# A change to a kernel

A Trainium2 kernel in raw Bass. Each change is traced through the code before it is run; then its result is given, and at the end why.

## The inputs

From the reference program:

~~~python
kernel_name = 'mk_dlrm_tower_d1_rec_r8_d1d704'
~~~

The reference program's inputs, by name, type and shape:

~~~text
dense_ctx: float32 [1024, 16]
ids: int32 [1024, 39]
tbl_0: float32 [1250, 16]
tbl_1: float32 [12500, 16]
tbl_2: float32 [1250, 16]
tbl_3: float32 [12500, 16]
tbl_4: float32 [12500, 16]
tbl_5: float32 [12500, 16]
tbl_6: float32 [125000, 16]
tbl_7: float32 [1000, 16]
tbl_8: float32 [1250, 16]
tbl_9: float32 [12500, 16]
tbl_10: float32 [1000, 16]
tbl_11: float32 [1000, 16]
tbl_12: float32 [125000, 16]
tbl_13: float32 [1250, 16]
tbl_14: float32 [12500, 16]
tbl_15: float32 [125000, 16]
tbl_16: float32 [12500, 16]
tbl_17: float32 [1250, 16]
tbl_18: float32 [12500, 16]
tbl_19: float32 [1000, 16]
tbl_20: float32 [12500, 16]
tbl_21: float32 [1250, 16]
tbl_22: float32 [125000, 16]
tbl_23: float32 [1000, 16]
tbl_24: float32 [1250, 16]
tbl_25: float32 [125000, 16]
tbl_26: float32 [1250, 16]
tbl_27: float32 [12500, 16]
tbl_28: float32 [12500, 16]
tbl_29: float32 [125000, 16]
tbl_30: float32 [12500, 16]
tbl_31: float32 [12500, 16]
tbl_32: float32 [12500, 16]
tbl_33: float32 [1000, 16]
tbl_34: float32 [1250, 16]
tbl_35: float32 [1000, 16]
tbl_36: float32 [1250, 16]
tbl_37: float32 [1250, 16]
tbl_38: float32 [12500, 16]
W_top1: float32 [272, 512]
b_top1: float32 [512]
W_top2: float32 [512, 256]
b_top2: float32 [256]
W_top3: float32 [256, 1]
L0_rec_W1: float32 [128, 39, 39]
L0_rec_b1: float32 [128]
L0_rec_W2: float32 [128, 128, 39]
L0_rec_b2: float32 [128]
~~~

## The kernel

This version passes the check below. Parts that the changes do not touch are left out, as marked.

~~~python
import itertools
from contextlib import ExitStack
import numpy as np
import concourse.bass as bass
from concourse import mybir
from concourse.alu_op_type import AluOpType as ALU
ACT = mybir.ActivationFunctionType
F32 = mybir.dt.float32
F32R = mybir.dt.float32r
I32 = mybir.dt.int32
P = 128
B, M, D = 1024, 39, 16
S = 128
CTX = 16
F1, F2 = 512, 256
BT = 32
Q = P // BT
DT = D // Q
N = DT * P
TILES = B // BT
PAIRS = 2 * TILES
LOOKUPS = -(-M // Q)
LOOKED = 8
SOON = 4
SHIFTS = (M + 1) // 2
ZP = 15
K1 = P
C1 = -(-(SHIFTS * M - ZP) // K1)
SPLIT = (0, 1, 2, 3, 4, 5)
ZH, ZW, ZL = 2 * M, 96, 112
ONE_H, ONE_L = ZH + ZP, ZW + ZP
MB = 4
MA = 12
MD = M - MA
D_BANKS = -(-MD // MB)
A_BANKS = -(-MA // MB)
D_LAST = 5
ORDER = "DDADDADDAD"
EARLY = 1
LATE = 4
SLOTS = len(ORDER)
TILE_SLOTS = 2 * SLOTS
RING = 3
assert ORDER.count("D") == D_BANKS and ORDER.count("A") == A_BANKS
BK_ACC1, BK_T = 6, 7
STT_PER_PAIR = 2 * MD + 2
ACT_PER_PAIR = 2 * MA
ADDS_PER_PAIR = A_BANKS + 3
LAST_ADDS = 4
LOOKUPS_FIRST, LOOKUPS_NEXT = 3 * LOOKUPS, 5
FIRST_TILES = 2
GROUPS = ((0, 512), (512, 960), (960, 1024))
def fields(kind, j):
    if kind == "D":
        return range(MB * j, min(MB * j + MB, MD))
    if kind == "L":
        return range(MB * (D_LAST + j), min(MB * (D_LAST + j) + MB, MD))
    return range(MD + MB * j, min(MD + MB * j + MB, M))
def d_banks(p):
    return D_LAST if p == PAIRS - 1 else D_BANKS
# ... lines 61 to 76 left out
BANK_SLOTS = bank_order()
BANKS = [bank for banks in BANK_SLOTS for bank in banks]
NTH = {bank: n for n, bank in enumerate(BANKS)}
LAST_BANKS = [2 * (n % RING) + sub for n in range(len(BANKS) - 3, len(BANKS)) for sub in range(2)]
TAIL_1, TAIL_2, TAIL_3 = (BK_ACC1, *LAST_BANKS[0:3]), LAST_BANKS[3:5], LAST_BANKS[5]
def stt_count(p, j):
    return p * STT_PER_PAIR + 2 * sum(len(fields("D", k)) for k in range(j + 1)) + 2 * (j == d_banks(p) - 1)
def act_count(p, j):
    return p * ACT_PER_PAIR + 2 * sum(len(fields("A", k)) for k in range(j + 1))
def last_count(j):
    return PAIRS * ACT_PER_PAIR + 2 * sum(len(fields("L", k)) for k in range(j + 1))
def layer1_steps(p, s):
    slot = SLOTS * p + s
    if 2 * slot <= C1:
        return [(1, v) for v in (2 * slot, 2 * slot + 1) if v <= C1]
    for t in range(2, TILES):
        at = TILE_SLOTS * (t - 2)
        first, apart = (15, 1) if t == 2 else (at + 11, 2) if t < SOON else (at + 6, 3)
        v, rest = divmod(slot - first, apart)
        if rest == 0 and 0 <= v <= C1:
            return [(t, v)]
    return []
def is_split(t, v):
    return t >= SOON and v in SPLIT
def splits(t, v):
    return sum(is_split(u, w) for u in range(t + 1) for w in range(C1) if (u, w) <= (t, v))
def split_after(p, j):
    slots = [s for s, kind in enumerate(ORDER) if kind == "D"] + [SLOTS]
    return [at for s in range(slots[j], slots[j + 1]) for at in layer1_steps(p, s) if is_split(*at)]
PUT_DVE, PUT_ACT = (0, 1), (2, 3)
def split_pair(t):
    return 2 * t - 4 if t < SOON else 2 * t - 5
SPLIT_IN = {split_pair(t): t for t in range(2, TILES)}
def turn_step(p, s):
    t = SPLIT_IN.get(p - 1)
    return t if t is not None and s == (3 if t == 2 else 0 if t < SOON else 4) else None
def lookups(p):
    return 7 if p < 6 else 6
def high_slots(p):
    return (6, 7) if p == 0 else (0, 1) if SPLIT_IN[p] < SOON else (3, 6)
def sums_step(p, s):
    return p // 2 - 1 if p % 2 == 0 and p and s == 5 else None
MLP_AT = {}
for g, tile, at in ((0, 17, (0, 8, 11, 14, 20, 28, 34)), (1, 30, (8, 11, 14, 17, 20, 23, 27))):
    for s, step in zip(at, [(1, c) for c in range(F1 // P)] + [(2, c) for c in range(F2 // P)] + [(3, 0)]):
        MLP_AT[TILE_SLOTS * tile + s] = (g, *step)
def mlp_step(p, s):
    return MLP_AT.get(SLOTS * p + s)
# ... lines 125 to 137 left out
STAGED = staging_uses()
STAGING = list(STAGED)
MLP_STEPS = [use[1:] for use in STAGING if use[0] == "mlp"]
def cin_tower(nc, table, ids_first, ids, first_row, w1a, w1b, fold, w2, b2, sel, ident, rows_sum, wt1, wt1c, bt1, wt2, bt2, wt3, ctx_t, out):
    with ExitStack() as stack:
        def sb(name, shape, dt=F32):
            return stack.enter_context(nc.sbuf_tensor(name, shape, dt))
        def sem(name):
            return stack.enter_context(nc.semaphore(name))
        ps = stack.enter_context(nc.psum_tensor("ps", [P, 8, N], F32))
        ids_sb = sb("ids_sb", [P, TILES, LOOKUPS], I32)
        first_row_sb = sb("first_row_sb", [P, LOOKUPS], I32)
        rows = sb("rows", [P, TILES, LOOKUPS], I32)
        looked = sb("looked", [P, LOOKED, LOOKUPS, D])
        e = sb("e", [P, TILES, M, DT])
        prod = sb("prod", [P, LOOKED, ZP * DT])
        e_hl = sb("e_hl", [P, LOOKED, P, DT])
        x0t = sb("x0t", [P, 2, N], F32R)
        sel_st = sb("sel_st", [2 * M, C1, K1])
        sel_r = sb("sel_r", [2 * M, C1, K1], F32R)
        ident_sb = sb("ident_sb", [P, P])
        rows_sum_sb = sb("rows_sum_sb", [P, BT])
        w1_sb = sb("w1_sb", [K1, C1 + 1, S])
# ... lines 161 to 181 left out
        xu = sb("xu", [S, 2 * BT])
        p1 = sb("p1", [S, B])
        p2t = sb("p2t", [S, B])
        bt1_sb = sb("bt1_sb", [P, F1 // P])
        bt2_sb = sb("bt2_sb", [P, F2 // P])
        wt1_sb = sb("wt1_sb", [P, 2, F1])
        wt1c_sb = sb("wt1c_sb", [CTX, F1])
        wt2_sb = sb("wt2_sb", [P, F1 // P, F2])
        wt3_sb = sb("wt3_sb", [P, F2 // P])
        ctx_sb = sb("ctx_sb", [CTX, B])
        hid1 = w2_st[:, 0:F1 // P * N].rearrange("p (c n) -> p c n", n=N)
        hid2 = w2_st[:, F1 // P * N:(F1 + F2) // P * N].rearrange("p (c n) -> p c n", n=N)
        y_sb = w2_st[0:1, (F1 + F2) // P * N:(F1 + F2) // P * N + B]
        s_ids = sem("s_ids")
        s_ids_all = sem("s_ids_all")
        s_sel = sem("s_sel")
        s_w1 = sem("s_w1")
        s_w2a = sem("s_w2a")
        s_w2d = sem("s_w2d")
        s_const = sem("s_const")
        s_mlpw = sem("s_mlpw")
        s_rows = sem("s_rows")
        s_look = [sem(f"s_look{t}") for t in range(TILES)]
        s_put = [sem(f"s_put{t}") for t in range(FIRST_TILES, TILES)]
        s_put_act = sem("s_put_act")
        s_put_dve = sem("s_put_dve")
        s_eh = sem("s_eh")
        s_el = sem("s_el")
        s_el_first = sem("s_el_first")
# ... lines 211 to 216 left out
        s_full = sem("s_full")
# ... lines 218 to 236 left out
        s_fy = sem("s_fy")
        s_fsum = sem("s_fsum")
# ... lines 239 to 245 left out
        mlp_weights = ((wt1_sb[:], wt1), (wt1c_sb[:], wt1c), (wt2_sb[:], wt2), (wt3_sb[:], wt3), (bt1_sb[:], bt1),
                       (bt2_sb[:], bt2), (ctx_sb[:], ctx_t))
        def emb(p, sub, m):
            return e[:, p // 2, m, 2 * (p % 2) + sub:2 * (p % 2) + sub + 1]
        def put_in_place(t, k, q):
            return (e[q * BT:(q + 1) * BT, t, k:M:Q, :],
                    looked[k * BT:(k + 1) * BT, t % LOOKED, 0:len(range(k, M, Q)), q * DT:(q + 1) * DT])
        def wait_put(engine, t):
            if t < FIRST_TILES:
                engine.wait_ge(s_put_act, Q * len(PUT_ACT) * (t + 1))
                engine.wait_ge(s_put_dve, Q * len(PUT_DVE) * (t + 1))
            else:
                engine.wait_ge(s_put[t - FIRST_TILES], 16 * Q * Q)
        def multiplied_out(engine, t):
            wait_put(engine, t)
            if t >= LOOKED:
                engine.wait_ge(s_eh, 3 * (t - LOOKED + 1))
            x = [e[:, t, m:m + ZP, :].rearrange("p m d -> p (m d)") for m in (0, SHIFTS - 1)]
            engine.tensor_tensor(prod[:, t % LOOKED, :], *x, ALU.mult).then_inc(s_prod_first if t < FIRST_TILES else s_prod, 1)
        def low_parts(engine, t):
            done, hl = s_el_first if t < FIRST_TILES else s_el, e_hl[:, t % LOOKED, :, :].rearrange("p m d -> p (m d)")
            engine.wait_ge(s_eh, 3 * t + 1)
            engine.tensor_tensor(hl[:, M * DT:2 * M * DT], e[:, t, :, :].rearrange("p m d -> p (m d)"), hl[:, 0:M * DT],
                                 ALU.subtract).then_inc(done, 1)
            engine.wait_ge(s_eh, 3 * t + 2)
            engine.tensor_tensor(hl[:, ZL * DT:(ZL + ZP) * DT], prod[:, t % LOOKED, :], hl[:, ZH * DT:(ZH + ZP) * DT],
                                 ALU.subtract).then_inc(done, 1)
        def y_bank(n, sub, width):
            return ps[:, 2 * (n % RING) + sub, 0:width]
        def drained(n):
            kind, p, j = BANKS[n]
            if kind == "L":
                return s_fy, last_count(j)
            return (s_stt, stt_count(p, j)) if kind == "D" else (s_fy, act_count(p, j))
        P1_OPS = 4
        with nc.Block() as block:
            @block.sync
            def _(sp):
                sp.dma_start(ids_sb[:, 0:FIRST_TILES, :], ids_first).then_inc(s_ids, 16)
                sp.dma_start(first_row_sb[:], first_row).then_inc(s_ids, 16)
                for dst, src in ((w1_sb[:], w1a), (w1b_sb[:], w1b), (fold_sb[:], fold)):
                    sp.dma_start(dst, src).then_inc(s_w1, 16)
                sp.dma_start(sel_st[:], sel).then_inc(s_sel, 16)
                sp.dma_start(ids_sb[:, FIRST_TILES:TILES, :], ids).then_inc(s_ids_all, 16)
                for dst, src in constants:
                    sp.dma_start(dst, src).then_inc(s_const, 16)
                sp.dma_start(w2_st[:, MD * S:], w2[:, MD * S:]).then_inc(s_w2a, 16)
                sp.dma_start(w2_st[:, 0:MD * S], w2[:, 0:MD * S]).then_inc(s_w2d, 16)
                sp.wait_ge(s_look[0], 16 * LOOKUPS)
                for dst, src in mlp_weights:
                    sp.dma_start(dst, src).then_inc(s_mlpw, 16)
                for t in range(FIRST_TILES, TILES):
                    sp.wait_ge(s_look[t], 16 * LOOKUPS)
                    for k in range(Q):
                        for q in range(Q):
                            sp.dma_start(*put_in_place(t, k, q)).then_inc(s_put[t - FIRST_TILES], 16)
                sp.wait_ge(s_tail, 7)
                sp.dma_start(out, y_sb).then_inc(s_out, 16)
                sp.wait_ge(s_out, 16)
            @block.gpsimd
            def _(pool):
                def look_up(n):
                    t, j = divmod(n, LOOKUPS)
                    if j == 0 and t >= LOOKED:
                        wait_put(pool, t - LOOKED)
                    nc.gpsimd.indirect_dma_start(
                        looked[:, t % LOOKED, j, :], None, table, bass.IndirectOffsetOnAxis(rows[:, t, j:j + 1], 0)
                    ).then_inc(s_look[t], 16)
                def added(p, k, j, out, a, b):
                    pool.wait_ge(s_fy, act_count(p, j))
                    if k:
                        pool.wait_ge(s_fsum, ADDS_PER_PAIR * p + k)
                    nc.gpsimd.tensor_tensor(out, a, b, ALU.add).then_inc(s_fsum, 1)
                def first_fields(p):
                    f = fy[:, p % 2, :, 0, :]
                    added(p, 0, 0, f, f, b2_sb[:].rearrange("p (o s) -> p o s", o=1).to_broadcast([P, 2, S]))
                def middle_fields(p):
                    added(p, 1, 1, fy[:, p % 2, :, 0:4, :], fy[:, p % 2, :, 0:4, :], fy[:, p % 2, :, 4:8, :])
                def four_to_two(p, k, j, m):
                    added(p, k, j, fy[:, p % 2, :, m:m + 2, :], fy[:, p % 2, :, m:m + 2, :], fy[:, p % 2, :, m + 2:m + 4, :])
                def last_two(p):
                    added(p, 4, 2, fy[:, p % 2, :, 0:2, :], fy[:, p % 2, :, 0:2, :], fy[:, p % 2, :, 8:10, :])
                def whole_sum(p):
                    if p >= LATE + 2:
                        pool.wait_ge(s_stt, stt_count(p - 2, 0))
                    elif p >= 2:
                        pool.wait_ge(s_late, 2 * (p - 1))
                    added(p, 5, 2, fsum[:, p % 2, :, :], fy[:, p % 2, :, 0, :], fy[:, p % 2, :, 1, :])
                def last_sum():
                    p, h, n = PAIRS - 1, (PAIRS - 2) % 2, ADDS_PER_PAIR * PAIRS
                    pool.wait_ge(s_fy, last_count(0))
                    pool.wait_ge(s_fsum, n)
                    nc.gpsimd.tensor_tensor(fy[:, h, :, 0:2, :], fy[:, h, :, 0:2, :], fy[:, h, :, 2:4, :], ALU.add).then_inc(s_fsum, 1)
                    pool.wait_ge(s_fy, last_count(1))
                    pool.wait_ge(s_fsum, n + 1)
                    nc.gpsimd.tensor_tensor(fy[:, h, :, 0:2, :], fy[:, h, :, 0:2, :], fy[:, h, :, 4:6, :], ALU.add).then_inc(s_fsum, 1)
                    pool.wait_ge(s_fsum, n + 2)
                    nc.gpsimd.tensor_tensor(fy[:, h, :, 0, :], fy[:, h, :, 0, :], fy[:, h, :, 6, :], ALU.add).then_inc(s_fsum, 1)
                    pool.wait_ge(s_stt, stt_count(p - 1, 0))
                    pool.wait_ge(s_fsum, n + 3)
                    nc.gpsimd.tensor_tensor(fsum[:, h, :, :], fy[:, h, :, 0, :], fy[:, h, :, 1, :], ALU.add).then_inc(s_fsum, 1)
                def position_sum(t):
                    pool.wait_ge(s_x1, t + 1)
                    src, n = x1[:, t % 2, :], P1_OPS * t
                    for half, dst in ((2 * P, xs[:]), (P, xt[:]), (2 * BT, xu[:]), (BT, p1[:, t * BT:(t + 1) * BT])):
                        if n:
                            pool.wait_ge(s_p1, n)
                        nc.gpsimd.tensor_tensor(dst, src[:, 0:half], src[:, half:2 * half], ALU.add).then_inc(s_p1, 1)
                        src, n = dst, n + 1
                pool.wait_ge(s_rows, 1)
                for n in range(FIRST_TILES * LOOKUPS):
                    look_up(n)
                pool.wait_ge(s_rows, 2)
                for n in range(FIRST_TILES * LOOKUPS, LOOKUPS_FIRST):
                    look_up(n)
                pool.wait_ge(s_const, 16 * len(constants))
                first_fields(0)
                middle_fields(0)
# ... lines 364 to 372 left out
                for p in range(PAIRS):
# ... lines 374 to 377 left out
                    def look_ahead(count):
                        for k in itertools.islice(ahead, count):
                            look_up(k)
                    if mine_soon:
                        multiplied_out(nc.gpsimd, mine)
                    look_ahead(1)
                    if mine is not None and not mine_soon:
                        multiplied_out(nc.gpsimd, mine)
                    if then < PAIRS:
                        middle_fields(then)
                    look_ahead(1)
                    if mine_soon:
                        low_parts(nc.gpsimd, mine)
                    if then < PAIRS:
                        four_to_two(then, 2, 1, 0)
                    look_ahead(1)
                    if then < PAIRS:
                        four_to_two(then, 3, 2, 8)
# ... lines 396 to 403 left out
                    look_ahead(1)
                    if mine is not None and not mine_soon:
                        low_parts(nc.gpsimd, mine)
                    if p + 2 < PAIRS:
                        first_fields(p + 2)
                    look_ahead(lookups(p))
                last_sum()
            @block.scalar
            def _(act):
                def scaled_fields(p, j):
                    nth = NTH["A", p, j]
                    if j == 0 and p >= 2:
                        act.wait_ge(s_fsum, ADDS_PER_PAIR * (p - 1))
                    act.wait_ge(s_y, nth + 1)
                    for k, m in enumerate(fields("A", j)):
                        for sub in range(2):
                            nc.scalar.activation(fy[:, p % 2, sub, m - MD, :], ps[:, 2 * (nth % RING) + sub, k * S:(k + 1) * S],
                                                 ACT.Copy, scale=emb(p, sub, m)).then_inc(s_fy, 1)
                def last_scaled_fields(j):
                    p = PAIRS - 1
                    nth = NTH["L", p, j]
                    act.wait_ge(s_fsum, ADDS_PER_PAIR * p)
                    act.wait_ge(s_y, nth + 1)
                    for k, m in enumerate(fields("L", j)):
                        for sub in range(2):
                            nc.scalar.activation(fy[:, (p - 1) % 2, sub, m - MB * D_LAST, :],
                                                 ps[:, 2 * (nth % RING) + sub, k * S:(k + 1) * S],
                                                 ACT.Copy, scale=emb(p, sub, m)).then_inc(s_fy, 1)
                def turned(t):
                    act.wait_ge(s_full, STAGED["turn", t] + 1)
                    if t >= 2:
                        act.wait_ge(s_mm1, C1 * (t - 1))
                    nc.scalar.activation(x0t[:, t % 2, :], ps[:, BK_T, :], ACT.Copy).then_inc(s_x0t, 1)
                def square(t, v):
                    k = C1 * t + v
                    if t == 0:
                        act.wait_ge(s_rep0, v + 1)
                        src = ps[:, v, :]
                    else:
                        act.wait_ge(s_full, STAGED["expand", t, v] + 1)
                        src = ps[:, BK_T, :]
                    if k >= 2:
                        act.wait_ge(s_mm1, k - 1)
                    if is_split(t, v):
                        nc.scalar.activation(zh[:, k % 2, :], src, ACT.Square).then_inc(s_z1, 1)
                        nc.scalar.activation(src, src, ACT.Square).then_inc(s_sq, 1)
                    else:
                        nc.scalar.activation(z1[:, k % 2, :], src, ACT.Square).then_inc(s_z1, 1)
                def first_layer(t):
                    act.wait_ge(s_mm1, C1 * (t + 1))
                    if t >= 2:
                        act.wait_ge(s_y, NTH["D", 2 * (t - 2) + 1, D_BANKS - 1] + 1)
                    nc.scalar.activation(x1h[:, t % 2, :], ps[:, BK_ACC1, :], ACT.Relu).then_inc(s_x1h, 1)
                    if t >= 2:
                        act.wait_ge(s_p1, P1_OPS * (t - 1))
                    nc.scalar.activation(x1[:, t % 2, :], ps[:, BK_ACC1, :], ACT.Relu, scale=0.5).then_inc(s_x1, 1)
                def put(t):
                    act.wait_ge(s_look[t], 16 * LOOKUPS)
                    for k in PUT_ACT:
                        for q in range(Q):
                            nc.scalar.activation(*put_in_place(t, k, q), ACT.Copy).then_inc(s_put_act, 1)
                def high_part(t):
                    wait_put(act, t)
                    if t >= LOOKED:
                        act.wait_ge(s_full, STAGED["turn", t - LOOKED] + 1)
                    nc.scalar.activation(e_hl[:, t % LOOKED, 0:M, :].bitcast(F32R), e[:, t, :, :], ACT.Copy).then_inc(s_eh, 1)
                def products_high(t):
                    if t == 0:
                        act.wait_ge(s_ones, 1)
                    if t < FIRST_TILES:
                        act.wait_ge(s_prod_first, t + 1)
                    else:
                        act.wait_ge(s_prod, t - FIRST_TILES + 1)
                    src = prod[:, t % LOOKED, :].rearrange("p (m d) -> p m d", d=DT)
                    for row in (ZH, ZW):
                        nc.scalar.activation(e_hl[:, t % LOOKED, row:row + ZP, :].bitcast(F32R), src, ACT.Copy).then_inc(s_eh, 1)
                def sums_turned(t):
                    act.wait_ge(s_full, STAGED["sums", t] + 1)
                    nc.scalar.activation(p2t[:, t * BT:(t + 1) * BT], ps[:, BK_T, 0:BT], ACT.Copy).then_inc(s_p2t, 1)
                def mlp(g, layer, c):
                    lo, hi = GROUPS[g]
                    n = hi - lo
                    act.wait_ge(s_full, STAGED["mlp", g, layer, c] + 1)
                    if layer == 1:
                        nc.scalar.activation(hid1[:, c, 0:n], ps[:, BK_T, 0:n], ACT.Relu,
                                             bias=bt1_sb[:, c:c + 1]).then_inc(s_hid, 1)
                    elif layer == 2:
                        nc.scalar.activation(hid2[:, c, 0:n], ps[:, BK_T, 0:n], ACT.Relu,
                                             bias=bt2_sb[:, c:c + 1]).then_inc(s_hid, 1)
                    else:
                        nc.scalar.activation(y_sb[:, lo:hi], ps[0:1, BK_T, 0:n], ACT.Copy).then_inc(s_hid, 1)
                act.wait_ge(s_sel, 16)
                nc.scalar.activation(sel_r[:], sel_st[:], ACT.Copy).then_inc(s_selr, 1)
                act.wait_ge(s_fold, 1)
                nc.scalar.activation(w1_sb[0:M, 0, :], ps[0:M, BK_ACC1, 0:S], ACT.Copy).then_inc(s_w1ok, 1)
                nc.scalar.activation(wz[:], w1_sb[:, C1, :], ACT.Copy, scale=2.0).then_inc(s_wzh, 1)
                act.wait_ge(s_w2a, 16)
                nc.scalar.activation(w2h[:, MD * S:], w2_st[:, MD * S:], ACT.Copy, scale=0.5).then_inc(s_w2h, 1)
                act.wait_ge(s_w1ok, 1)
                nc.scalar.activation(w1h[:], w1_sb[:, 0:C1, :], ACT.Copy).then_inc(s_w1h, 1)
                put(0)
                high_part(0)
# ... lines 506 to 519 left out
                for p in range(PAIRS):
                    mine = SPLIT_IN.get(p)
                    for s in range(SLOTS):
# ... lines 523 to 532 left out
                            mlp(*step)
                        for kind, q, j in BANK_SLOTS[1 + SLOTS * p + s]:
                            if kind == "A":
                                scaled_fields(q, j)
                            elif kind == "L":
                                last_scaled_fields(j)
                        if mine is not None and s == high_slots(p)[0]:
                            high_part(mine)
                        if mine is not None and s == high_slots(p)[1]:
                            products_high(mine)
                sums_turned(TILES - 1)
                lo, hi = GROUPS[2]
                n = hi - lo
                for c in range(F1 // P):
                    act.wait_ge(s_tail_mm, c + 1)
                    nc.scalar.activation(hid1[:, c, 0:n], ps[:, TAIL_1[c], 0:n], ACT.Relu, bias=bt1_sb[:, c:c + 1]).then_inc(s_tail, 1)
                for c in range(F2 // P):
                    act.wait_ge(s_tail_mm, F1 // P + c + 1)
                    nc.scalar.activation(hid2[:, c, 0:n], ps[:, TAIL_2[c], 0:n], ACT.Relu,
                                         bias=bt2_sb[:, c:c + 1]).then_inc(s_tail, 1)
                act.wait_ge(s_tail_mm, F1 // P + F2 // P + 1)
                nc.scalar.activation(y_sb[:, lo:hi], ps[0:1, TAIL_3, 0:n], ACT.Copy).then_inc(s_tail, 1)
            @block.vector
            def _(dve):
                def put(t):
                    dve.wait_ge(s_look[t], 16 * LOOKUPS)
                    for k in PUT_DVE:
                        for q in range(Q):
                            nc.vector.tensor_copy(*put_in_place(t, k, q)).then_inc(s_put_dve, 1)
                def w2_low(cols):
                    nc.vector.scalar_tensor_tensor(w2l[:, cols], w2_st[:, cols], 0.5, w2h[:, cols], ALU.mult,
                                                   ALU.subtract).then_inc(s_w2l, 1)
                def square_low(t, v):
                    k = C1 * t + v
                    dve.wait_ge(s_sq, splits(t, v))
                    if k >= 2:
                        dve.wait_ge(s_mm1, k - 1)
                    nc.vector.tensor_tensor(zl[:, k % 2, :], ps[:, BK_T, :], zh[:, k % 2, :], ALU.subtract).then_inc(s_zl, 1)
                def first_layer_low(t):
                    dve.wait_ge(s_x1, t + 1)
                    nc.vector.scalar_tensor_tensor(x1l[:, t % 2, :], ps[:, BK_ACC1, :], 0.0, x1h[:, t % 2, :], ALU.max,
                                                   ALU.subtract).then_inc(s_x1l, 1)
                dve.wait_ge(s_ids, 2 * 16)
                row = first_row_sb[:].rearrange("p (o x) -> p o x", o=1)
                nc.vector.tensor_tensor(rows[:, 0:FIRST_TILES, :], ids_sb[:, 0:FIRST_TILES, :],
                                        row.to_broadcast([P, FIRST_TILES, LOOKUPS]), ALU.add).then_inc(s_rows, 1)
                nc.vector.memset(e_hl[:, :, ZH:P, :], 1.0).then_inc(s_ones, 1)
                dve.wait_ge(s_w1, 3 * 16)
                nc.vector.tensor_tensor(w1_sb[:], w1_sb[:], w1b_sb[:], ALU.add).then_inc(s_w1sum, 1)
                dve.wait_ge(s_ids_all, 16)
                nc.vector.tensor_tensor(rows[:, FIRST_TILES:TILES, :], ids_sb[:, FIRST_TILES:TILES, :],
                                        row.to_broadcast([P, TILES - FIRST_TILES, LOOKUPS]), ALU.add).then_inc(s_rows, 1)
                dve.wait_ge(s_wzh, 1)
                nc.vector.scalar_tensor_tensor(wz[ZW:ZL, :], w1_sb[ZW:ZL, C1, :], 2.0, wz[ZW:ZL, :], ALU.mult,
                                               ALU.subtract).then_inc(s_wz, 1)
                put(0)
                multiplied_out(nc.vector, 0)
                low_parts(nc.vector, 0)
                dve.wait_ge(s_w2h, 1)
                w2_low(slice(MD * S, M * S))
                dve.wait_ge(s_w2d, 16)
                nc.vector.tensor_scalar(w2h[:, 0:MD * S], w2_st[:, 0:MD * S], 0.5, None, ALU.mult).then_inc(s_w2h, 1)
                dve.wait_ge(s_w2h, 2)
                w2_low(slice(0, MD * S))
                dve.wait_ge(s_w1h, 1)
                nc.vector.tensor_tensor(w1l[:], w1_sb[:, 0:C1, :], w1h[:], ALU.subtract).then_inc(s_w1l, 1)
                first_layer_low(0)
                put(1)
                multiplied_out(nc.vector, 1)
                low_parts(nc.vector, 1)
                for p in range(PAIRS):
                    n = p * STT_PER_PAIR
                    last = d_banks(p) - 1
                    for j in range(last + 1):
                        nth = NTH["D", p, j]
                        dve.wait_ge(s_y, nth + 1)
                        for k, m in enumerate(fields("D", j)):
                            for sub in range(2):
                                if m == 0 and p >= LATE:
                                    dve.wait_ge(s_fsum, ADDS_PER_PAIR * (p + 1))
                                if n >= 2:
                                    dve.wait_ge(s_stt, n - 1)
                                y = ps[:, 2 * (nth % RING) + sub, k * S:(k + 1) * S]
                                if m == 0 and p < LATE:
                                    nc.vector.tensor_scalar(acc[:, sub, :], y, emb(p, sub, m), None, ALU.mult).then_inc(s_stt, 1)
                                    n += 1
                                    continue
                                nc.vector.scalar_tensor_tensor(
                                    acc[:, sub, :] if m < fields("D", last)[-1] else y, y, emb(p, sub, m),
                                    acc[:, sub, :] if m else fsum[:, p % 2, sub, :], ALU.mult, ALU.add).then_inc(s_stt, 1)
                                n += 1
                        if p % 2 == 0 and j == (3 if p else 5) and p // 2 + 1 < TILES:
                            first_layer_low(p // 2 + 1)
                        for at in split_after(p, j):
                            square_low(*at)
                    for sub in range(2):
                        x2 = ps[:, 2 * (nth % RING) + sub, k * S:(k + 1) * S]
                        if p < LATE:
                            dve.wait_ge(s_fsum, ADDS_PER_PAIR * (p + 1))
                            dve.wait_ge(s_stt, stt_count(p, last) - 3 + sub)
                            nc.vector.scalar_tensor_tensor(x2, x2, 0.0, fsum[:, p % 2, sub, :], ALU.add, ALU.add).then_inc(s_late, 1)
                            dve.wait_ge(s_late, 2 * p + sub + 1)
                        elif p == PAIRS - 1:
                            dve.wait_ge(s_fsum, ADDS_PER_PAIR * PAIRS + LAST_ADDS)
                            dve.wait_ge(s_stt, stt_count(p, last) - 3 + sub)
                            nc.vector.scalar_tensor_tensor(x2, x2, 0.0, fsum[:, (p - 1) % 2, sub, :], ALU.add, ALU.add).then_inc(s_late, 1)
                            dve.wait_ge(s_late, 2 * LATE + sub + 1)
                        mine = p2[:, p // 2 % 2, :]
                        dve.wait_ge(s_stt, n - 1 + sub)
                        if p % 2 or sub:
                            nc.vector.scalar_tensor_tensor(mine, x2, 0.0, mine, ALU.max, ALU.add).then_inc(s_stt, 1)
                        else:
                            if p >= 4:
                                dve.wait_ge(s_full, STAGED["sums", p // 2 - 2] + 1)
                            nc.vector.tensor_scalar(mine, x2, 0.0, None, ALU.max).then_inc(s_stt, 1)
                        n += 1
            @block.tensor
            def _(pe):
                def staging(use):
                    if STAGED[use]:
                        kind, *at = STAGING[STAGED[use] - 1]
                        if kind == "turn":
                            pe.wait_ge(s_x0t, at[0] + 1)
                        elif kind == "expand":
                            if is_split(*at):
                                pe.wait_ge(s_zl, splits(*at))
                            else:
                                pe.wait_ge(s_z1, C1 * at[0] + at[1] + 1)
                        elif kind == "sums":
                            pe.wait_ge(s_p2t, at[0] + 1)
                        else:
                            pe.wait_ge(s_hid, MLP_STEPS.index(tuple(at)) + 1)
                def turn(t):
                    pe.wait_ge(s_eh, 3 * t + 3)
                    if t < FIRST_TILES:
                        pe.wait_ge(s_el_first, 2 * t + 2)
                    else:
                        pe.wait_ge(s_el, 2 * (t - FIRST_TILES) + 2)
                    staging(("turn", t))
                    for d in range(DT):
                        mm = nc.tensor.transpose(ps[:, BK_T, d * P:(d + 1) * P],
                                                 e_hl[:, t % LOOKED, :, d], ident_sb[:])
                    mm.then_inc(s_full, 1)
                def expand(t, v):
                    if v == 0:
                        pe.wait_ge(s_x0t, t + 1)
                    if t == 0:
                        nc.tensor.matmul(ps[:, v, :], sel_r[:, v, :], x0t[0:2 * M, t % 2, :], start=True,
                                         stop=True).then_inc(s_rep0, 1)
                    else:
                        staging(("expand", t, v))
                        nc.tensor.matmul(ps[:, BK_T, :], sel_r[:, v, :], x0t[0:2 * M, t % 2, :], start=True,
                                         stop=True).then_inc(s_full, 1)
                def layer1_products(t):
                    if t:
                        pe.wait_ge(s_x1l, t)
                    nc.tensor.matmul(ps[:, BK_ACC1, :], wz[:], x0t[:, t % 2, :], start=True, stop=False)
                def layer1(t, v):
                    k = C1 * t + v
                    pe.wait_ge(s_z1, k + 1)
                    if is_split(t, v):
                        nc.tensor.matmul(ps[:, BK_ACC1, :], w1h[:, v, :], zh[:, k % 2, :], start=False, stop=False)
                        nc.tensor.matmul(ps[:, BK_ACC1, :], w1l[:, v, :], zh[:, k % 2, :], start=False, stop=False)
                        pe.wait_ge(s_zl, splits(t, v))
                        mm = nc.tensor.matmul(ps[:, BK_ACC1, :], w1h[:, v, :], zl[:, k % 2, :], start=False, stop=(v == C1 - 1))
                    else:
                        mm = nc.tensor.matmul(ps[:, BK_ACC1, :], w1_sb[:, v, :], z1[:, k % 2, :], start=False,
                                              stop=(v == C1 - 1))
                    mm.then_inc(s_mm1, 1)
                def layer1_at(t, v):
                    if v < C1:
                        expand(t, v)
                    if v:
                        layer1(t, v - 1)
                    else:
                        layer1_products(t)
# ... lines 709 to 728 left out
                def sums(t):
                    pe.wait_ge(s_stt, stt_count(2 * t + 1, d_banks(2 * t + 1) - 1))
                    staging(("sums", t))
                    mm = nc.tensor.matmul(ps[:, BK_T, 0:BT], p2[:, t % 2, :], rows_sum_sb[:], start=True, stop=True)
                    mm.then_inc(s_full, 1)
                def mlp(g, layer, c):
                    lo, hi = GROUPS[g]
                    f, y = slice(c * P, (c + 1) * P), ps[:, BK_T, 0:hi - lo]
                    if layer == 1:
                        if c == 0:
                            pe.wait_ge(s_mlpw, 16 * len(mlp_weights))
                            pe.wait_ge(s_p2t, hi // BT)
                            pe.wait_ge(s_p1, P1_OPS * hi // BT)
                        terms = [(wt1_sb[:, 0, f], p1[:, lo:hi]), (wt1_sb[:, 1, f], p2t[:, lo:hi]),
                                 (wt1c_sb[:, f], ctx_sb[:, lo:hi])]
                    elif layer == 2:
                        pe.wait_ge(s_hid, 7 * g + 4)
                        terms = [(wt2_sb[:, k, f], hid1[:, k, 0:hi - lo]) for k in range(F1 // P)]
                    else:
                        pe.wait_ge(s_hid, 7 * g + 6)
                        y = ps[0:1, BK_T, 0:hi - lo]
                        terms = [(wt3_sb[:, k:k + 1], hid2[:, k, 0:hi - lo]) for k in range(F2 // P)]
                    staging(("mlp", g, layer, c))
                    for k, (w, x) in enumerate(terms):
                        mm = nc.tensor.matmul(y, w, x, start=(k == 0), stop=(k == len(terms) - 1))
                    mm.then_inc(s_full, 1)
                pe.wait_ge(s_const, 16 * len(constants))
                pe.wait_ge(s_w1sum, 1)
                for v in range(C1):
# ... lines 758 to 772 left out
                for p in range(PAIRS):
                    for s in range(SLOTS):
# ... lines 775 to 782 left out
                        if step := mlp_step(p, s):
                            mlp(*step)
                lo, hi = GROUPS[2]
                n = hi - lo
                pe.wait_ge(s_p1, P1_OPS * TILES)
                pe.wait_ge(s_mlpw, 16 * len(mlp_weights))
                for c in range(F1 // P):
                    f = slice(c * P, (c + 1) * P)
                    if c == 1:
                        pe.wait_ge(*drained(len(BANKS) - 3))
                    elif c == 3:
                        pe.wait_ge(*drained(len(BANKS) - 2))
                    nc.tensor.matmul(ps[:, TAIL_1[c], 0:n], wt1_sb[:, 0, f], p1[:, lo:hi], start=True, stop=False)
                    nc.tensor.matmul(ps[:, TAIL_1[c], 0:n], wt1c_sb[:, f], ctx_sb[:, lo:hi], start=False, stop=False)
                sums(TILES - 1)
                pe.wait_ge(s_p2t, TILES)
                for c in range(F1 // P):
                    f = slice(c * P, (c + 1) * P)
                    nc.tensor.matmul(ps[:, TAIL_1[c], 0:n], wt1_sb[:, 1, f], p2t[:, lo:hi], start=False, stop=True).then_inc(s_tail_mm, 1)
                for c in range(F2 // P):
                    f = slice(c * P, (c + 1) * P)
# ... lines 804 to 808 left out
                for k in range(F2 // P):
                    pe.wait_ge(s_tail, F1 // P + k + 1)
                    mm = nc.tensor.matmul(ps[0:1, TAIL_3, 0:n], wt3_sb[:, k:k + 1], hid2[:, k, 0:n], start=(k == 0),
                                          stop=(k == F2 // P - 1))
                mm.then_inc(s_tail_mm, 1)
def pair_rows():
    n = np.arange(C1 * K1).reshape(C1, K1)
    n = n + ZP * (n >= (SHIFTS - 1) * M)
    shift, h = n // M, n % M
    return h, (h + shift) % M, shift, shift < SHIFTS
def selection():
    sel = np.zeros((2 * M, C1, K1), np.float32)
    h, m, _, there = pair_rows()
    for p in range(K1):
        for k in range(C1):
            if there[k, p]:
                sel[[h[k, p], m[k, p]], k, p] = 1
    sel[M:] = sel[:M]
    return sel
def kernel(**inputs):
# ... lines 829 to 837 left out
    for row in (ZH, ZW, ZL):
# ... lines 839 to 842 left out
    for row in (h, m):
        fold[pp, kk, row[kk, pp]] = np.where(shift[kk, pp] > 0, -1, 1)
    tables = [x[f"tbl_{f}"] for f in range(M)]
    ids = np.zeros((TILES, BT, LOOKUPS * Q), np.int32)
    ids[:, :, 0:M] = x["ids"].reshape(TILES, BT, M)
    ids = ids.reshape(TILES, BT, LOOKUPS, Q).transpose(3, 1, 0, 2).reshape(P, TILES, LOOKUPS)
    first_row = np.zeros(LOOKUPS * Q, np.int32)
    first_row[1:M] = list(itertools.accumulate(t.shape[0] for t in tables))[:-1]
    first_row = np.repeat(first_row.reshape(LOOKUPS, Q).T, BT, axis=0)
    arrays = {
        "ids_first": ids[:, 0:FIRST_TILES], "ids": ids[:, FIRST_TILES:], "first_row": first_row,
        "w1a": w1a, "w1b": w1b, "fold": fold,
        "w2": x["L0_rec_W2"].transpose(1, 2, 0).reshape(S, M * S),
        "b2": np.broadcast_to(x["L0_rec_b2"], (P, S)),
        "sel": selection(), "ident": np.eye(P, dtype=np.float32), "rows_sum": np.tile(np.eye(BT, dtype=np.float32), (Q, 1)),
        "wt1": x["W_top1"][:2 * S].reshape(2, S, F1).transpose(1, 0, 2), "wt1c": x["W_top1"][2 * S:],
        "bt1": x["b_top1"].reshape(F1 // P, P).T,
        "wt2": x["W_top2"].reshape(F1 // P, P, F2).transpose(1, 0, 2),
        "bt2": x["b_top2"].reshape(F2 // P, P).T,
        "wt3": x["W_top3"].reshape(F2 // P, P).T,
        "ctx_t": x["dense_ctx"].T,
    }
    nc = bacc.Bacc("TRN2", target_bir_lowering=False, num_devices=1)
    data, aps = {}, {}
    for name, a in {**arrays, "table": np.concatenate(tables)}.items():
        data[f"in_{name}"] = np.ascontiguousarray(a)
        aps[name] = nc.dram_tensor(f"in_{name}", a.shape, mybir.dt.from_np(a.dtype), kind="ExternalInput").ap()
    out = nc.dram_tensor("out_y", (B, 1), F32, kind="ExternalOutput").ap()
# ... lines 871 to 874 left out
~~~

## The check

Each version is built for the chip and then run in the instruction-level simulator with its race detector on. The run must end, and the outputs must be finite and agree with the reference within bounds. A version can fail by a data race, a semaphore race, a deadlock, NaN or inf, wrong values, a read of memory that it has not written, or a refusal by the build. The simulator fills memory that was never written with NaN and refuses most reads of bytes that still belong to an earlier tile.

## Change 1, to the kernel above

~~~diff
--- before.py
+++ after.py
@@ -12,6 +12,8 @@
 B, M, D = 1024, 39, 16
 S = 128
 CTX = 16
+CTX_ROWS = (0, 32, 64)
+CTX_K = CTX_ROWS[-1] + CTX
 F1, F2 = 512, 256
 BT = 32
 Q = P // BT
@@ -21,7 +23,8 @@
 PAIRS = 2 * TILES
 LOOKUPS = -(-M // Q)
 LOOKED = 8
-SOON = 4
+HELD = 4
+SOON = 6
 SHIFTS = (M + 1) // 2
 ZP = 15
 K1 = P
@@ -37,7 +40,7 @@
 D_LAST = 5
 ORDER = "DDADDADDAD"
 EARLY = 1
-LATE = 4
+LATE = 7
 SLOTS = len(ORDER)
 TILE_SLOTS = 2 * SLOTS
 RING = 3
@@ -111,9 +114,10 @@
     t = SPLIT_IN.get(p - 1)
     return t if t is not None and s == (3 if t == 2 else 0 if t < SOON else 4) else None
 def lookups(p):
-    return 7 if p < 6 else 6
+    return 6 if p == 0 or p >= 4 else 5
 def high_slots(p):
-    return (6, 7) if p == 0 else (0, 1) if SPLIT_IN[p] < SOON else (3, 6)
+    return (6, 7) if p == 0 else (4, 5) if p == 2 else (1, 4) if SPLIT_IN[p] < SOON else (3, 6)
+CONTEXT_AT, CONTEXT_LOW = (14, 9), (16, 18)
 def sums_step(p, s):
     return p // 2 - 1 if p % 2 == 0 and p and s == 5 else None
 MLP_AT = {}
@@ -151,7 +155,7 @@
         looked = sb("looked", [P, LOOKED, LOOKUPS, D])
         e = sb("e", [P, TILES, M, DT])
         prod = sb("prod", [P, LOOKED, ZP * DT])
-        e_hl = sb("e_hl", [P, LOOKED, P, DT])
+        e_hl = sb("e_hl", [P, HELD, P, DT])
         x0t = sb("x0t", [P, 2, N], F32R)
         sel_st = sb("sel_st", [2 * M, C1, K1])
         sel_r = sb("sel_r", [2 * M, C1, K1], F32R)
@@ -185,10 +189,12 @@
         bt1_sb = sb("bt1_sb", [P, F1 // P])
         bt2_sb = sb("bt2_sb", [P, F2 // P])
         wt1_sb = sb("wt1_sb", [P, 2, F1])
-        wt1c_sb = sb("wt1c_sb", [CTX, F1])
+        wt1c_sb = sb("wt1c_sb", [CTX_K, F1])
+        wt1c_r = sb("wt1c_r", [CTX_K, F1], F32R)
         wt2_sb = sb("wt2_sb", [P, F1 // P, F2])
         wt3_sb = sb("wt3_sb", [P, F2 // P])
-        ctx_sb = sb("ctx_sb", [CTX, B])
+        ctx_sb = sb("ctx_sb", [CTX_K, B])
+        ctx_r = sb("ctx_r", [CTX_K, B], F32R)
         hid1 = w2_st[:, 0:F1 // P * N].rearrange("p (c n) -> p c n", n=N)
         hid2 = w2_st[:, F1 // P * N:(F1 + F2) // P * N].rearrange("p (c n) -> p c n", n=N)
         y_sb = w2_st[0:1, (F1 + F2) // P * N:(F1 + F2) // P * N + B]
@@ -200,6 +206,8 @@
         s_w2d = sem("s_w2d")
         s_const = sem("s_const")
         s_mlpw = sem("s_mlpw")
+        s_ctxh = sem("s_ctxh")
+        s_ctxl = sem("s_ctxl")
         s_rows = sem("s_rows")
         s_look = [sem(f"s_look{t}") for t in range(TILES)]
         s_put = [sem(f"s_put{t}") for t in range(FIRST_TILES, TILES)]
@@ -263,7 +271,7 @@
             x = [e[:, t, m:m + ZP, :].rearrange("p m d -> p (m d)") for m in (0, SHIFTS - 1)]
             engine.tensor_tensor(prod[:, t % LOOKED, :], *x, ALU.mult).then_inc(s_prod_first if t < FIRST_TILES else s_prod, 1)
         def low_parts(engine, t):
-            done, hl = s_el_first if t < FIRST_TILES else s_el, e_hl[:, t % LOOKED, :, :].rearrange("p m d -> p (m d)")
+            done, hl = s_el_first if t < FIRST_TILES else s_el, e_hl[:, t % HELD, :, :].rearrange("p m d -> p (m d)")
             engine.wait_ge(s_eh, 3 * t + 1)
             engine.tensor_tensor(hl[:, M * DT:2 * M * DT], e[:, t, :, :].rearrange("p m d -> p (m d)"), hl[:, 0:M * DT],
                                  ALU.subtract).then_inc(done, 1)
@@ -383,10 +391,12 @@
                     look_ahead(1)
                     if mine is not None and not mine_soon:
                         multiplied_out(nc.gpsimd, mine)
+                    if p == 2:
+                        low_parts(nc.gpsimd, mine)
                     if then < PAIRS:
                         middle_fields(then)
                     look_ahead(1)
-                    if mine_soon:
+                    if mine_soon and p != 2:
                         low_parts(nc.gpsimd, mine)
                     if then < PAIRS:
                         four_to_two(then, 2, 1, 0)
@@ -464,9 +474,9 @@
                             nc.scalar.activation(*put_in_place(t, k, q), ACT.Copy).then_inc(s_put_act, 1)
                 def high_part(t):
                     wait_put(act, t)
-                    if t >= LOOKED:
-                        act.wait_ge(s_full, STAGED["turn", t - LOOKED] + 1)
-                    nc.scalar.activation(e_hl[:, t % LOOKED, 0:M, :].bitcast(F32R), e[:, t, :, :], ACT.Copy).then_inc(s_eh, 1)
+                    if t >= HELD:
+                        act.wait_ge(s_full, STAGED["turn", t - HELD] + 1)
+                    nc.scalar.activation(e_hl[:, t % HELD, 0:M, :].bitcast(F32R), e[:, t, :, :], ACT.Copy).then_inc(s_eh, 1)
                 def products_high(t):
                     if t == 0:
                         act.wait_ge(s_ones, 1)
@@ -476,7 +486,11 @@
                         act.wait_ge(s_prod, t - FIRST_TILES + 1)
                     src = prod[:, t % LOOKED, :].rearrange("p (m d) -> p m d", d=DT)
                     for row in (ZH, ZW):
-                        nc.scalar.activation(e_hl[:, t % LOOKED, row:row + ZP, :].bitcast(F32R), src, ACT.Copy).then_inc(s_eh, 1)
+                        nc.scalar.activation(e_hl[:, t % HELD, row:row + ZP, :].bitcast(F32R), src, ACT.Copy).then_inc(s_eh, 1)
+                def context_high():
+                    act.wait_ge(s_mlpw, 16 * len(mlp_weights))
+                    nc.scalar.activation(ctx_r[:], ctx_sb[:], ACT.Copy).then_inc(s_ctxh, 1)
+                    nc.scalar.activation(wt1c_r[:], wt1c_sb[:], ACT.Copy).then_inc(s_ctxh, 1)
                 def sums_turned(t):
                     act.wait_ge(s_full, STAGED["sums", t] + 1)
                     nc.scalar.activation(p2t[:, t * BT:(t + 1) * BT], ps[:, BK_T, 0:BT], ACT.Copy).then_inc(s_p2t, 1)
@@ -536,6 +550,8 @@
                                 scaled_fields(q, j)
                             elif kind == "L":
                                 last_scaled_fields(j)
+                        if (p, s) == CONTEXT_AT:
+                            context_high()
                         if mine is not None and s == high_slots(p)[0]:
                             high_part(mine)
                         if mine is not None and s == high_slots(p)[1]:
@@ -568,6 +584,14 @@
                     if k >= 2:
                         dve.wait_ge(s_mm1, k - 1)
                     nc.vector.tensor_tensor(zl[:, k % 2, :], ps[:, BK_T, :], zh[:, k % 2, :], ALU.subtract).then_inc(s_zl, 1)
+                def context_low():
+                    rows = slice(CTX_ROWS[1], CTX_ROWS[1] + CTX)
+                    dve.wait_ge(s_ctxh, 1)
+                    nc.vector.tensor_tensor(ctx_r[rows, :], ctx_sb[rows, :], ctx_r[rows, :], ALU.subtract).then_inc(s_ctxl, 1)
+                def context_weights_low():
+                    rows = slice(CTX_ROWS[2], CTX_ROWS[2] + CTX)
+                    dve.wait_ge(s_ctxh, 2)
+                    nc.vector.tensor_tensor(wt1c_r[rows, :], wt1c_sb[rows, :], wt1c_r[rows, :], ALU.subtract).then_inc(s_ctxl, 1)
                 def first_layer_low(t):
                     dve.wait_ge(s_x1, t + 1)
                     nc.vector.scalar_tensor_tensor(x1l[:, t % 2, :], ps[:, BK_ACC1, :], 0.0, x1h[:, t % 2, :], ALU.max,
@@ -625,6 +649,10 @@
                             first_layer_low(p // 2 + 1)
                         for at in split_after(p, j):
                             square_low(*at)
+                    if p == CONTEXT_LOW[0]:
+                        context_low()
+                    elif p == CONTEXT_LOW[1]:
+                        context_weights_low()
                     for sub in range(2):
                         x2 = ps[:, 2 * (nth % RING) + sub, k * S:(k + 1) * S]
                         if p < LATE:
@@ -671,7 +699,7 @@
                     staging(("turn", t))
                     for d in range(DT):
                         mm = nc.tensor.transpose(ps[:, BK_T, d * P:(d + 1) * P],
-                                                 e_hl[:, t % LOOKED, :, d], ident_sb[:])
+                                                 e_hl[:, t % HELD, :, d], ident_sb[:])
                     mm.then_inc(s_full, 1)
                 def expand(t, v):
                     if v == 0:
@@ -737,10 +765,11 @@
                     if layer == 1:
                         if c == 0:
                             pe.wait_ge(s_mlpw, 16 * len(mlp_weights))
+                            pe.wait_ge(s_ctxl, 2)
                             pe.wait_ge(s_p2t, hi // BT)
                             pe.wait_ge(s_p1, P1_OPS * hi // BT)
                         terms = [(wt1_sb[:, 0, f], p1[:, lo:hi]), (wt1_sb[:, 1, f], p2t[:, lo:hi]),
-                                 (wt1c_sb[:, f], ctx_sb[:, lo:hi])]
+                                 (wt1c_r[:, f], ctx_r[:, lo:hi])]
                     elif layer == 2:
                         pe.wait_ge(s_hid, 7 * g + 4)
                         terms = [(wt2_sb[:, k, f], hid1[:, k, 0:hi - lo]) for k in range(F1 // P)]
@@ -786,6 +815,7 @@
                 n = hi - lo
                 pe.wait_ge(s_p1, P1_OPS * TILES)
                 pe.wait_ge(s_mlpw, 16 * len(mlp_weights))
+                pe.wait_ge(s_ctxl, 2)
                 for c in range(F1 // P):
                     f = slice(c * P, (c + 1) * P)
                     if c == 1:
@@ -793,7 +823,7 @@
                     elif c == 3:
                         pe.wait_ge(*drained(len(BANKS) - 2))
                     nc.tensor.matmul(ps[:, TAIL_1[c], 0:n], wt1_sb[:, 0, f], p1[:, lo:hi], start=True, stop=False)
-                    nc.tensor.matmul(ps[:, TAIL_1[c], 0:n], wt1c_sb[:, f], ctx_sb[:, lo:hi], start=False, stop=False)
+                    nc.tensor.matmul(ps[:, TAIL_1[c], 0:n], wt1c_r[:, f], ctx_r[:, lo:hi], start=False, stop=False)
                 sums(TILES - 1)
                 pe.wait_ge(s_p2t, TILES)
                 for c in range(F1 // P):
@@ -849,18 +879,21 @@
     first_row = np.zeros(LOOKUPS * Q, np.int32)
     first_row[1:M] = list(itertools.accumulate(t.shape[0] for t in tables))[:-1]
     first_row = np.repeat(first_row.reshape(LOOKUPS, Q).T, BT, axis=0)
+    wt1c, ctx_t = np.zeros((CTX_K, F1), np.float32), np.zeros((CTX_K, B), np.float32)
+    for row in CTX_ROWS:
+        wt1c[row:row + CTX], ctx_t[row:row + CTX] = x["W_top1"][2 * S:], x["dense_ctx"].T
     arrays = {
         "ids_first": ids[:, 0:FIRST_TILES], "ids": ids[:, FIRST_TILES:], "first_row": first_row,
         "w1a": w1a, "w1b": w1b, "fold": fold,
         "w2": x["L0_rec_W2"].transpose(1, 2, 0).reshape(S, M * S),
         "b2": np.broadcast_to(x["L0_rec_b2"], (P, S)),
         "sel": selection(), "ident": np.eye(P, dtype=np.float32), "rows_sum": np.tile(np.eye(BT, dtype=np.float32), (Q, 1)),
-        "wt1": x["W_top1"][:2 * S].reshape(2, S, F1).transpose(1, 0, 2), "wt1c": x["W_top1"][2 * S:],
+        "wt1": x["W_top1"][:2 * S].reshape(2, S, F1).transpose(1, 0, 2), "wt1c": wt1c,
         "bt1": x["b_top1"].reshape(F1 // P, P).T,
         "wt2": x["W_top2"].reshape(F1 // P, P, F2).transpose(1, 0, 2),
         "bt2": x["b_top2"].reshape(F2 // P, P).T,
         "wt3": x["W_top3"].reshape(F2 // P, P).T,
-        "ctx_t": x["dense_ctx"].T,
+        "ctx_t": ctx_t,
     }
     nc = bacc.Bacc("TRN2", target_bir_lowering=False, num_devices=1)
     data, aps = {}, {}
~~~

### Trace

1. Hunks in order.
- `CTX_ROWS = (0, 32, 64)`, `CTX_K` = 80.
- `HELD = 4`; `SOON` 4 to 6 (enters `layer1_steps`, `is_split`, `split_pair`, `turn_step`, `high_slots`, `mine_soon`).
- `LATE` 4 to 7 (`s_late`, `s_fsum`, `s_stt` waits).
- `lookups`, `high_slots` retimed; `CONTEXT_AT`, `CONTEXT_LOW` new.
- `e_hl` 8 slots to 4; `low_parts`, `high_part`, `products_high`, `turn` index it with `t % HELD`.
- `wt1c_sb`, `ctx_sb` 80 partitions; new F32R `wt1c_r`, `ctx_r`; semaphores `s_ctxh`, `s_ctxl`.
- Pool: `low_parts` moved earlier at p = 2.
- ACT `context_high`; DVE `context_low`, `context_weights_low`.
- PE waits `s_ctxl >= 2`, reads `wt1c_r`, `ctx_r`.
- Host: three copies of context and weights, zeros between.

2. Space per partition. `e_hl` slot: 128 × 4 × 4 = 2048 B, so four slots fewer free 8192 B. `wt1c_r` adds 2048 B, `ctx_r` 4096 B; the two `_sb` tensors keep their row length. Net −2048 B.

3. Context arithmetic. After the ACT copies all 80 rows of both `_r` tensors hold high parts. DVE turns `ctx_r[32:48]` and `wt1c_r[64:80]` into low parts. The contraction gives rows 0–15 w_h·c_h, rows 32–47 w_h·c_l, rows 64–79 w_l·c_h, zeros elsewhere from `np.zeros`. Only w_l·c_l is dropped. Every row is written by the DMA, then by the copy, before PE reads.

4. Legality. Both inputs of each subtract start at the same partition (32, or 64), so the refusal for differing start partitions in the Trainium skill, "VectorE: DVE Perf Modes", does not apply. The DMAs go float32 into float32 tensors, no cast on SP. Both matmul operands are F32R, start at partition 0, K = 80, M = 128; n is 512, 448, 64, within one bank. Per the Trainium skill, "PSUM — Partial Sum Buffer", a matmul without `first_mm` adds where the bits are set; the first term has `start=True` over the same 128 partitions and columns. On mixing float32 and float32r terms in one group the Trainium skill does not say.

5. Context ordering. `context_high` waits `s_mlpw >= 16·7` = 112, the full count. `s_ctxh` 1 follows the `ctx_r` copy, 2 the `wt1c_r` copy; DVE waits 1 at p = 16, 2 at p = 18. PE waits `s_ctxl >= 2`, the final total. Can that wait block? First `mlp` step: slot 20·17 = 340, pair 34. DVE passes p = 18 needing only banks of pairs ≤ 18; ACT issues at (14, 9); the MLP weight DMAs are issued after `s_look[0]` alone. No cycle.

6. New schedule. `split_pair`: t = 2..5 → pairs 0, 2, 4, 6; t = 6 → 7, t = 7 → 9; keys distinct. Turns: t=2 slot 13, t=3 30, t=4 50, t=5 70, t=6 pair 8 s 4 = 84, t=7 104. `layer1_steps` with C1 = ceil(765/128) = 6: t=3 slots 31–43, t=4 51–63, t=5 71–83, t=6 86–104, t=7 106–124. No slot shared; each expansion follows its turn. Turn 7 shares slot 104 with (6, 6), which expands nothing; the same pattern holds at every later tile. `splits` now starts at t = 6 and is used alike by PE and DVE, while ACT tests `is_split`: `s_sq` and `s_zl` reach 1 at (6, 0). `staging_uses`, `bank_order`, `layer2` and parts of the engine loops are left out.

7. Is an `e_hl` slot overwritten before its reader finishes? Slot 0 serves t = 0, 4, 8. `high_part(4)` waits `s_full >= STAGED["turn", 0] + 1`, incremented by the last transpose of turn 0; matmuls complete in program order on PE. `turn(0)` itself waited `s_eh >= 3` and `s_el_first >= 2`, so earlier writers and the reads of `low_parts(0)` are done. `products_high(4)` follows that wait on the ACT queue. `low_parts(4)` waits `s_eh >= 13` and 14, which follow it. For t = 31: wait on turn 27, slot 3. Closed by the `t - HELD` wait.

8. Can that wait deadlock? `high_part(4)` in pair 4 needs turn 0 (prologue); t=5 pair 6 needs turn 1; t=6 pair 7 needs turn 2 (slot 13); t=7 pair 9 needs turn 3 (slot 30); later t in pair 2t−5 needs a turn in pair 2t−12. All lie in the past.

9. Stale rows in a reused slot. The memset sets rows 78–127 to 1.0 in all four slots. Per tile the writes cover 0–38, 39–77, 78–92, 96–110, 112–126; rows 93–95, 111, 127 stay 1.0. `prod` keeps 8 slots and its wait `3 * (t - LOOKED + 1)` still matches.

10. Pool order against `high_slots`. For a soon tile pool runs `multiplied_out(mine)`, a lookup, then `low_parts`, waiting `s_eh` 3t+1, 3t+2. At p = 2 (t = 3) `low_parts` now precedes `middle_fields(then)`; ACT must reach s = 4 and 5 of pair 2 without it. `first_fields(p + 2)` closes each trip, which points to `then` = p + 1. ACT's waits on pool: `scaled_fields(q, 0)` needs `s_fsum >= 6(q−1)`, sums of pair q−2. For q = 3 that is 12, pair 1, finished in trip 0; q = 4 would need pair 2, finished in trip 1. Pool has passed both. PE's ring needs DVE drains; with LATE = 7 DVE waits for `s_fsum` only at the end of a pair while p < 7: pair 2 needs 18, given in trip 1. `turn(3)` at slot 30 then finds `s_el >= 4`. At p = 4, 6 slots (1, 4): `middle_fields(p+1)` waits the second A bank of pair p+1, which must be issued on ACT independent of `low_parts`; PE needs `low_parts` only at pair p+1, s = 0, and the old code ran this order at p = 2 with turn at the same s = 0. Where bank (A, p+1, 1) sits depends on `bank_order`, left out.

11. LATE = 7. `s_late` gains 2 per pair p < 7, total 14, then 15, 16 for the last pair via `2 * LATE + sub + 1`. `whole_sum(p)` for p = 2..8 waits `2(p−1)`: p = 8 waits 14, the last read of `fsum[:, 0]` by pair 6. From p = 9 it waits `stt_count(p−2, 0)`, pair 7 reading `fsum` at m = 0. `STT_PER_PAIR` increments are unchanged in both branches. Counts agree.

12. Lookup totals. 320 lookups, 35 before the loop. Each trip has four printed `look_ahead(1)` plus `lookups(p)`: at least 5–6, against 5 needed per pair; `islice` stops at the end. Does pool wait on a tile it has not looked up? `multiplied_out(3)` at p = 2 needs lookups to 40, issued in trip 0 (35 + 6). t = 4 at p = 4 needs 50; trips 1–3 add 15. How `ahead` is bounded is left out. Overwrites of `looked` keep `wait_put(pool, t - LOOKED)`, whose DMAs depend only on `s_look` of earlier tiles.

13. Weighing. No printed line yields a certain fault. The riskiest new access is the overwrite of `e_hl[:, t % HELD]`, closed by `act.wait_ge(s_full, STAGED["turn", t - HELD] + 1)`; next the PE read of `ctx_r`, closed by `pe.wait_ge(s_ctxl, 2)`. Remaining possibilities are a cycle in the retimed early pairs (step 10) and a builder check on the F32R operands. The forecast is a pass.

Verdict before the run: it passes the check (chance of passing: 77 in 100).

### Result

The version passed the check. It also gave the right result on a Trainium2 chip.

## Why change 1 passed

A near version failed with a data race:

~~~text
RaceCondition: Serialization hazard (Pool instruction with Q7 core 2 reading SBUF partitions 32-47 then Pool instruction with Q7 core 0 reading SBUF partitions 32-47): the earlier instruction is Pool instruction #315 and engine Pool is only synchronized with Pool instructions through #312 when the current instruction issues; two Q7 cores both reading, or both writing, the same 16 SBUF partitions at the same time can corrupt data and hang the Pool engine (seen on trn2 hardware). Make the Pool engine wait for the earlier instruction's completion before it issues the current one.
Earlier instruction:
[cut]
~~~

From that version to this one:

~~~diff
--- before.py
+++ after.py
@@ -353,12 +353,4 @@
                     pool.wait_ge(s_fsum, n + 3)
                     nc.gpsimd.tensor_tensor(fsum[:, h, :, :], fy[:, h, :, 0, :], fy[:, h, :, 1, :], ALU.add).then_inc(s_fsum, 1)
-                def context_low():
-                    rows = slice(CTX_ROWS[1], CTX_ROWS[1] + CTX)
-                    pool.wait_ge(s_ctxh, 1)
-                    nc.gpsimd.tensor_tensor(ctx_r[rows, :], ctx_sb[rows, :], ctx_r[rows, :], ALU.subtract).then_inc(s_ctxl, 1)
-                def context_weights_low():
-                    rows = slice(CTX_ROWS[2], CTX_ROWS[2] + CTX)
-                    pool.wait_ge(s_ctxh, 2)
-                    nc.gpsimd.tensor_tensor(wt1c_r[rows, :], wt1c_sb[rows, :], wt1c_r[rows, :], ALU.subtract).then_inc(s_ctxl, 1)
                 def position_sum(t):
                     pool.wait_ge(s_x1, t + 1)
@@ -426,8 +418,4 @@
                         first_fields(p + 2)
                     look_ahead(lookups(p))
-                    if p == CONTEXT_LOW[0]:
-                        context_low()
-                    elif p == CONTEXT_LOW[1]:
-                        context_weights_low()
                 last_sum()
             @block.scalar
@@ -597,4 +585,12 @@
                         dve.wait_ge(s_mm1, k - 1)
                     nc.vector.tensor_tensor(zl[:, k % 2, :], ps[:, BK_T, :], zh[:, k % 2, :], ALU.subtract).then_inc(s_zl, 1)
+                def context_low():
+                    rows = slice(CTX_ROWS[1], CTX_ROWS[1] + CTX)
+                    dve.wait_ge(s_ctxh, 1)
+                    nc.vector.tensor_tensor(ctx_r[rows, :], ctx_sb[rows, :], ctx_r[rows, :], ALU.subtract).then_inc(s_ctxl, 1)
+                def context_weights_low():
+                    rows = slice(CTX_ROWS[2], CTX_ROWS[2] + CTX)
+                    dve.wait_ge(s_ctxh, 2)
+                    nc.vector.tensor_tensor(wt1c_r[rows, :], wt1c_sb[rows, :], wt1c_r[rows, :], ALU.subtract).then_inc(s_ctxl, 1)
                 def first_layer_low(t):
                     dve.wait_ge(s_x1, t + 1)
@@ -654,4 +650,8 @@
                         for at in split_after(p, j):
                             square_low(*at)
+                    if p == CONTEXT_LOW[0]:
+                        context_low()
+                    elif p == CONTEXT_LOW[1]:
+                        context_weights_low()
                     for sub in range(2):
                         x2 = ps[:, 2 * (nth % RING) + sub, k * S:(k + 1) * S]
~~~

The fragile place is the pair of 16-partition subtracts, `ctx_r[rows, :]` on partitions 32–47 and `wt1c_r[rows, :]` on 64–79. They hold because they are `nc.vector.tensor_tensor`, ordered after the copies by `dve.wait_ge(s_ctxh, 1)` and `dve.wait_ge(s_ctxh, 2)`. Both SBUF inputs of each start at one partition, as the Trainium skill, "VectorE: DVE Perf Modes", requires.

The near version issued them as `nc.gpsimd.tensor_tensor`, waiting only on `s_ctxh`, which ACT increments. The message shows Q7 core 2, then core 0, reading partitions 32–47, with Pool synchronized through #312 and the earlier instruction at #315. The core 0 reader is likely `context_low`, since `CTX_ROWS[1]` = 32 and `CTX` = 16 give exactly 32–47. The earlier instruction is cut; it is likely a full-width Pool instruction from the same trip.

The deciding rule comes from the message: two Q7 cores must not read, or write, the same 16 partitions at once. The Trainium skill, "GPSIMD Engine Reference", says consecutive Pool instructions are no barrier between cores, but names only a read after another core's write.

The printed Pool subtracts, adds and multiplies that remain slice from partition 0. The near version on a chip: not run.

The trace in hindsight. Steps 4, 5 and 7 decided it: equal start partitions, the `s_ctxh`/`s_ctxl` chain, the `t - HELD` wait. No step noted that the engine chosen for the subtracts mattered. Step 5's "needing only banks of pairs ≤ 18" is too narrow: by p = 18 DVE also waits on `s_fsum`, `s_x1` and `s_sq`.

Step 8 is false in part: "needs a turn in pair 2t−12" holds from t = 10. For t = 8 and 9 the turns lie in pairs 5 and 7, that is 2t−11, still past.

Step 10 guessed `then` = p + 1, rested on the left-out `bank_order`, and leaned on the old code, whose `high_slots` at p = 2 were (0, 1), not (1, 4). Its list of ACT's waits on Pool also leaves out `s_prod` and `s_p1`. Step 12's totals per trip rested on the left-out `ahead`. Its "whose DMAs" is false for t = 8 and 9: there `wait_put` waits on the ACT and DVE copies of tiles 0 and 1, through `s_put_act` and `s_put_dve`.

The result settles both doubts: no cycle in the early pairs, and the build accepts the F32R operands.

To carry over. When a change adds an elementwise instruction on a partition slice that does not start at 0, check which engine issues it. On Pool, check that a wait or an explicit drain orders it after the earlier Pool instructions in which another Q7 core reads the partitions that it reads, or writes those that it writes.
